# Rescheduling of the field lower parts, the block-diagonal rows and the pool engine's look-ahead products inside the group body

A Trainium2 kernel in raw Bass, reviewed for correctness before it was run.

## The reference

~~~python
import numpy as np
import jax
import jax.numpy as jnp
def _softmax(x, axis=-1):
    return jax.nn.softmax(x, axis=axis)
def _gelu(x):
    return jax.nn.gelu(x, approximate=True)
def _silu(x):
    return jax.nn.silu(x)
def _sigmoid(x):
    return jax.nn.sigmoid(x)
def _layernorm(x, axis=-1, eps=1e-05):
    m = jnp.mean(x, axis=axis, keepdims=True)
    v = jnp.var(x, axis=axis, keepdims=True)
    return (x - m) / jnp.sqrt(v + eps)
def _scatter_add(tgt, idx, src, axis=0):
    return tgt.at[idx].add(src)
def _segment_sum(src, seg, n):
    return jax.ops.segment_sum(src, seg, n)
kernel_name = 'mk_rec_standalone_d1_rec_r8_ea7a4e'
def setup_inputs(seed: int=0):
    np.random.seed(seed)
    _w = jnp.asarray
    def _rec_inputs():
        import jax
        import jax.numpy as jnp
        _rk = jax.random.key(seed)
        r_input = -0.000520686 + 1.00062 * jax.random.normal(jax.random.fold_in(_rk, 1), (512, 64, 16), jnp.float32)
        return r_input
    r_input = _rec_inputs()
    def _L0_rec_setup():
        import jax, jax.numpy as jnp
        import numpy as np
        BATCH, FIELDS, EMBED = (256, 64, 16)
        LAYERS = [128, 128, 128]
        key = jax.random.key(seed)
        ks = jax.random.split(key, 7)
        inp = {'input': jax.random.normal(ks[0], (BATCH, FIELDS, EMBED), dtype=jnp.float32)}
        in_ch = [FIELDS * FIELDS, FIELDS * LAYERS[0], FIELDS * LAYERS[1]]
        for i, (cin, cout) in enumerate(zip(in_ch, LAYERS)):
            scale = 1.0 / np.sqrt(cin)
            inp[f'W{i}'] = jax.random.uniform(ks[1 + 2 * i], (cout, cin), jnp.float32, -scale, scale)
            inp[f'b{i}'] = jax.random.uniform(ks[2 + 2 * i], (cout,), jnp.float32, -scale, scale)
        return inp
    _L0_rec_all = _L0_rec_setup()
    _L0_rec_in = {k: v for k, v in _L0_rec_all.items() if k in ('W0', 'b0', 'W1', 'b1', 'W2', 'b2')}
    del _L0_rec_all
    return {'r_input': r_input, 'L0_rec_W0': _L0_rec_in['W0'], 'L0_rec_b0': _L0_rec_in['b0'], 'L0_rec_W1': _L0_rec_in['W1'], 'L0_rec_b1': _L0_rec_in['b1'], 'L0_rec_W2': _L0_rec_in['W2'], 'L0_rec_b2': _L0_rec_in['b2']}
def reference(r_input, L0_rec_W0, L0_rec_b0, L0_rec_W1, L0_rec_b1, L0_rec_W2, L0_rec_b2):
    import jax
    import jax.numpy as jnp
    def _L0_rec_ref(input, W0, b0, W1, b1, W2, b2):
        import jax, jax.numpy as jnp
        import numpy as np
        BATCH, FIELDS, EMBED = (256, 64, 16)
        LAYERS = [128, 128, 128]
        params = [(W0, b0), (W1, b1), (W2, b2)]
        x_vec = input
        outs = []
        for W, b in params:
            z = jnp.einsum('bhd,bfd->bhfd', x_vec, input)
            B, h, f, d = z.shape
            z = z.reshape(B, h * f, d)
            x_vec = jnp.einsum('oc,bcd->bod', W, z) + b[None, :, None]
            outs.append(x_vec.sum(axis=2))
        return jnp.concatenate(outs, axis=1)
    y = _L0_rec_ref(r_input, L0_rec_W0, L0_rec_b0, L0_rec_W1, L0_rec_b1, L0_rec_W2, L0_rec_b2)
    return y
_drawn_inputs = setup_inputs
def setup_inputs(seed=0):
    import zlib
    import numpy as np
    out = dict(_drawn_inputs(seed))
    spreads = {}
    factors = {}
    for name, (base, spread) in spreads.items():
        noise = np.random.default_rng([zlib.crc32(name.encode()), seed]).standard_normal(out[name].shape)
        drawn = base * np.exp(spread * noise) if base else spread * noise
        out[name] = jnp.asarray(drawn.astype(out[name].dtype))
    for name, factor in factors.items():
        out[name] = (out[name] * factor).astype(out[name].dtype)
    return out
~~~

## The kernel before

This version passed the check below.

~~~python
from contextlib import ExitStack
import concourse.bass as bass
from concourse import mybir
F32 = mybir.dt.float32
F32R = mybir.dt.float32r
ALU = mybir.AluOpType
ACT = mybir.ActivationFunctionType
AX = mybir.AxisListType
B, F, D = 512, 64, 16
O = 128
P = 128
L = 3
TILE_B = P // D
HALF = P // 2
HALF_B = TILE_B // 2
TILES = 4
GROUP = TILES * P
GROUP_B = TILES * TILE_B
GROUPS = B // GROUP_B
QUARTERS = 4
QG = GROUPS // QUARTERS
QB = B // QUARTERS
ZT = F // 4 + 1
ZLAST = F // 2
ZCOPIES = 3
UPPER_LOWER, LOWER_UPPER = slice(ZLAST, 2 * ZLAST), slice(2 * ZLAST, 3 * ZLAST)
ZSLOTS = 6
ZPARTS = 4
CF = 4
CHUNK = CF * O
CHUNKS = F // CF
YB = 4
HELPED = (1, 4, 6, 9, 12, 14)
HN = len(HELPED)
SUMMED = tuple(c for c in range(CHUNKS) if c not in HELPED)
SN = CF * len(SUMMED)
HSLOTS = 3
POOL_STEPS = HN + 1
X2H_AT, X2L_AT = 8, 10
LAYER2_AT = 14
OWN_AT = 9
BDL_AT = (11, 13, 15, 15)
QUARTER_PARTS = 8
QUARTER_AT = [CHUNKS + 2 + k for k in range(QUARTER_PARTS)]
LOWER_AT = 4
SUM_AT = 6
FIELDS_LOWER_AT = 14
AHEAD_AT = [9 + t * 46 // (ZT - 1) for t in range(ZT)]
PARTS_BEFORE = 5
LOWER_BEFORE = 4
TURN_AT = 30
SPLIT_AT = AHEAD_AT[-1] + 1
LOWER_AFTER = 3
W2_AT = 10
W1_LEAD = 3
W2_LOADED_AT = 13
POOL_PAIRS = 17
PRODUCTS_IN = (6, 5, 5, 1)
def zslot(t):
    return t % ZSLOTS
def last_in(t, slots):
    return max(range(t % slots, ZT, slots))
def cin_kernel(nc, x, w0, b0, w1, b1, w2, b2, out):
    with ExitStack() as ctx:
        def sb(name, shape, dt=F32):
            return ctx.enter_context(nc.sbuf_tensor(name, shape, dt))
        def ps(name, shape):
            return ctx.enter_context(nc.psum_tensor(name, shape, F32))
        def sem(name):
            return ctx.enter_context(nc.semaphore(name))
        w1h = sb("w1h", [P, CHUNKS, CHUNK], F32R)
        w1l = sb("w1l", [P, CHUNKS, CHUNK], F32R)
        w2t = sb("w2t", [P, F, O])
        gram = sb("gram", [P, F, QB])
        w0h = sb("w0h", [P, ZT, O], F32R)
        w0l = sb("w0l", [P, ZT - 1, O], F32R)
        z = sb("z", [P, ZSLOTS, GROUP])
        zh = sb("zh", [P, ZPARTS, GROUP], F32R)
        zl = sb("zl", [P, ZPARTS, GROUP], F32R)
        xg = sb("xg", [P, GROUP])
        x1h = sb("x1h", [P, GROUP], F32R)
        x1l = sb("x1l", [P, GROUP], F32R)
        x0t = sb("x0t", [P, TILES, F])
        x0th = sb("x0th", [P, TILES, F], F32R)
        x0tl = sb("x0tl", [P, TILES, F])
        bdh = sb("bdh", [P, 2, HALF_B, F], F32R)
        bdl = sb("bdl", [P, 2, HALF_B, F], F32R)
        acc = sb("acc", [P, 2, CF, O])
        prod = sb("prod", [P, HSLOTS, CF, O])
        pacc = sb("pacc", [P, CF, O])
        x2 = sb("x2", [P, 2, O])
        x2h = sb("x2h", [P, 2, O], F32R)
        x2l = sb("x2l", [P, 2, O], F32R)
        own_r = sb("own_r", [P, TILE_B], F32R)
        ident = sb("ident", [P, P])
        own = sb("own", [P, TILE_B])
        own_half = sb("own_half", [P, HALF_B])
        b0c = sb("b0c", [P, 1])
        b2c = sb("b2c", [P, 1])
        b0d = sb("b0d", [P, 1])
        b2d = sb("b2d", [P, 1])
        b1r = sb("b1r", [P, O])
        sums = sb("sums", [P, L, B])
        sums0, sums1 = sums[:, 0], sums[:, 1]
        sums2_from_1 = sums[:].rearrange("p l b -> p (l b)")[:, 2 * B - QB:]
        w1raw = w2t[:].rearrange("p f o -> p (f o)")
        w2raw = gram[:].rearrange("p f b -> p (f b)")
        w0raw = w2raw[:, 0:F * F]
        w0pair = w2raw[:, F * F:F * F + ZT * P]
        outs = z[:].rearrange("p t n -> p (t n)")[:, 0:(B // P) * L * O].rearrange(
            "p (r n) -> p r n", r=B // P)
        y = [ps(f"y{i}", [P, CHUNK]) for i in range(YB)]
        l0 = ps("l0", [P, GROUP])
        l2p = ps("l2p", [P, 2, CHUNK])
        xt = ps("xt", [P, TILES, F])
        s1 = l2p[:, 1, HALF_B * F:HALF_B * F + TILE_B]
        l2 = xt[:].rearrange("p t f -> p (t f)")[:, 0:QB]
        w0_loaded = sem("w0_loaded")
        w1_loaded = sem("w1_loaded")
        w2_loaded = sem("w2_loaded")
        bias_loaded = sem("bias_loaded")
        ones_set = sem("ones_set")
        consts_made = sem("consts_made")
        pair_made = sem("pair_made")
        far_pair_made = sem("far_pair_made")
        bias_made = sem("bias_made")
        prep_made = sem("prep_made")
        wh_made = sem("wh_made")
        w2_turned = sem("w2_turned")
        w2_kept = sem("w2_kept")
        xg_loaded = sem("xg_loaded")
        b_loaded = [sem(f"b_loaded{i}") for i in range(ZSLOTS)]
        z_made = sem("z_made")
        zh_made = sem("zh_made")
        zl_made = sem("zl_made")
        z_used = sem("z_used")
        xt_made = sem("xt_made")
        x0t_made = sem("x0t_made")
        own_made = sem("own_made")
        x0tl_made = sem("x0tl_made")
        bdh_made = sem("bdh_made")
        bdl_made = sem("bdl_made")
        x2h_made = sem("x2h_made")
        x2l_made = sem("x2l_made")
        x1h_made = sem("x1h_made")
        x1l_made = sem("x1l_made")
        l0_used = sem("l0_used")
        y_made = sem("y_made")
        y_used = [sem(f"y_used{i}") for i in range(YB)]
        acc_step = sem("acc_step")
        prod_made = sem("prod_made")
        pool_step = sem("pool_step")
        x2_made = sem("x2_made")
        l2p_made = sem("l2p_made")
        l2p_used = sem("l2p_used")
        l2_made = sem("l2_made")
        l2_used = sem("l2_used")
        sums_made = sem("sums_made")
        turned = sem("turned")
        outs_made = [sem("outs_made0"), sem("outs_made1")]
        stored = sem("stored")
        W0_STEPS = -(-ZT // 4)
        def steps_before(lead):
            steps = [("w0", r, r % YB) for r in range(W0_STEPS)]
            for i in range(CHUNKS + lead):
                if i < CHUNKS:
                    steps.append(("w1", i, i % YB))
                steps += [("l0", t, None) for t in range(ZT) if t * CHUNKS // ZT == i - lead]
            return steps
        PREP, PE_PREP = steps_before(0), steps_before(W1_LEAD)
        def turned_in(steps):
            return sum(what != "l0" for what, _, _ in steps)
        def uses(steps, bank):
            return sum(b == bank for _, _, b in steps)
        def weights(of_w0, of_w1, what, r, bank):
            if what == "w1":
                return of_w1[:, r, :], y[bank][:]
            if r < W0_STEPS - 1:
                return of_w0[:, 4 * r:4 * r + 4, :], y[bank][:].rearrange("p (t o) -> p t o", o=O)
            rows = slice(0, z_rows(ZT - 1)) if of_w0 is w0h else UPPER_LOWER
            return w0h[rows, ZT - 1, :], y[bank][rows, 0:O]
        def z_rows(t):
            return P if t < ZT - 1 else ZCOPIES * ZLAST
        def tile_added(tile):
            return SN * tile + 2 * SN
        def x2_ready(tile):
            return tile + 3
        def layer2_ready(tile):
            return tile + 3
        def pool_at(tile, step):
            return POOL_STEPS * tile + (POOL_STEPS + 1 + step)
        FIRST, LAST = slice(0, TILES - 1), slice(TILES - 1, TILES)
        def columns(tiles):
            return slice(tiles.start * P, tiles.stop * P)
        def groups(engine, body):
            body(0, "first")
            with engine.Fori(1, GROUPS - 1) as n:
                body(n, "inner")
            body(GROUPS - 1, "last")
        block = ctx.enter_context(nc.Block())
        @block.sync
        def _(sp):
            def front(n, first):
                if first:
                    rows = x[0:GROUP_B]
                else:
                    rows = x[bass.ds(n * GROUP_B, GROUP_B), :, :]
                    sp.wait_ge(z_made, ZT * n)
                    sp.wait_ge(xt_made, n)
                for half in range(2):
                    sp.dma_start(xg[half * F:(half + 1) * F, :].rearrange("f (b d) -> f b d", d=D),
                                 rows.rearrange("b f d -> f b d")).then_inc(xg_loaded, 16)
                sp.wait_ge(xg_loaded, 32 * n + 32)
                for t in range(ZT):
                    if t >= ZSLOTS:
                        sp.wait_ge(zl_made, ZT * n + (t - ZSLOTS + 1))
                    elif not first:
                        sp.wait_ge(zl_made, ZT * (n - 1) + (last_in(t, ZSLOTS) + 1))
                    shift, slot = 2 * t, zslot(t)
                    if t < ZT - 1:
                        for half in range(2):
                            sp.dma_start(z[half * F:(half + 1) * F, slot, :],
                                         xg[shift + half:shift + half + F, :]).then_inc(b_loaded[slot], 16)
                    else:
                        rows = z_rows(t)
                        sp.dma_start(z[0:rows, slot, :], xg[shift:shift + rows, :]).then_inc(b_loaded[slot], 32)
            front(0, True)
            with sp.Fori(1, GROUPS) as n:
                front(n, False)
            for r in range(B // P):
                sp.wait_ge(outs_made[r % 2], r // 2 + 1)
                sp.dma_start(out[r * P:(r + 1) * P, :], outs[:, r, :]).then_inc(stored, 16)
            sp.wait_ge(stored, 16 * (B // P))
        def pair_weights(tensor_tensor, shifts):
            for s in shifts:
                to = s * F
                whole = F - s if s < F // 2 else ZLAST
                a = w0raw[:, s:s + (whole - 1) * (F + 1) + 1:F + 1]
                b = w0raw[:, s * F:s * F + (whole - 1) * (F + 1) + 1:F + 1]
                for copy in range(1 if s < F // 2 else ZCOPIES):
                    last = tensor_tensor(w0pair[:, to + copy * ZLAST:to + copy * ZLAST + whole], a, b, ALU.add)
                if s < F // 2:
                    r = F - s
                    a = w0raw[:, r * F:r * F + (s - 1) * (F + 1) + 1:F + 1]
                    b = w0raw[:, r:r + (s - 1) * (F + 1) + 1:F + 1]
                    last = tensor_tensor(w0pair[:, to + r:to + F], a, b, ALU.add)
            return last
        @block.gpsimd
        def _(pool):
            pool.sem_inc(pool_step, POOL_STEPS + 1)
            pool.sem_inc(x2_made, 2)
            nc.gpsimd.memset(ident[:], 0.0)
            nc.gpsimd.memset(own[:], 1.0).then_inc(ones_set, 1)
            pool.wait_ge(ones_set, 1)
            nc.gpsimd.affine_select(out=ident[:], in_=ident[:], compare_op=ALU.not_equal, fill=1.0, base=0,
                                    pattern=[[-1, P]], channel_multiplier=1).then_inc(ones_set, 1)
            nc.gpsimd.affine_select(out=own[:], in_=own[:], compare_op=ALU.is_ge, fill=0.0, base=0,
                                    pattern=[[-D, TILE_B]], channel_multiplier=1).then_inc(ones_set, 1)
            pool.wait_ge(ones_set, 3)
            nc.gpsimd.affine_select(out=own[:], in_=own[:], compare_op=ALU.is_ge, fill=0.0, base=D - 1,
                                    pattern=[[D, TILE_B]], channel_multiplier=-1).then_inc(consts_made, 1)
            def product(n, t):
                slot, rows = zslot(t), z_rows(t)
                of_group = len(range(slot, ZT, ZSLOTS))
                pool.wait_ge(b_loaded[slot], 32 * (of_group * n + t // ZSLOTS + 1))
                nc.gpsimd.tensor_tensor(z[0:rows, slot, :], z[0:rows, slot, :], xg[0:rows, :],
                                        ALU.mult).then_inc(z_made, 1)
            def add_products(tile, h):
                pool.wait_ge(prod_made, HN * tile + (HN + h + 1))
                pool.wait_ge(pool_step, pool_at(tile, h - 1))
                if h == 1:
                    pool.wait_ge(x2_made, x2_ready(tile - 1))
                    nc.gpsimd.tensor_tensor(pacc[:], prod[:, 0], prod[:, 1], ALU.add).then_inc(pool_step, 1)
                else:
                    nc.gpsimd.tensor_tensor(pacc[:], pacc[:], prod[:, h % HSLOTS], ALU.add).then_inc(pool_step, 1)
            def combine(tile, slot):
                pool.wait_ge(acc_step, tile_added(tile))
                pool.wait_ge(pool_step, pool_at(tile, HN - 1))
                nc.gpsimd.tensor_tensor(pacc[:], pacc[:], acc[:, slot], ALU.add).then_inc(pool_step, 1)
                pool.wait_ge(pool_step, pool_at(tile, HN))
                nc.gpsimd.tensor_tensor(pacc[:, 0:2], pacc[:, 0:2], pacc[:, 2:4], ALU.add).then_inc(pool_step, 1)
                pool.wait_ge(pool_step, pool_at(tile, HN + 1))
                pool.wait_ge(l2p_made, layer2_ready(tile - 2))
                nc.gpsimd.tensor_tensor(x2[:, slot], pacc[:, 0], pacc[:, 1], ALU.add).then_inc(x2_made, 1)
            def body(n, kind):
                ahead = iter(range(ZT))
                for j in range(TILES):
                    tile = n * TILES + j
                    mine = PRODUCTS_IN[j] if kind != "last" else 0
                    for _ in range(min(mine, 2)):
                        product(n + 1, next(ahead))
                    if kind != "first" or j > 0:
                        combine(tile - 1, (j - 1) % 2)
                    for h in range(1, HN):
                        if 2 + h <= mine:
                            product(n + 1, next(ahead))
                        add_products(tile, h)
            pool.wait_ge(w0_loaded, 16)
            pair_weights(nc.gpsimd.tensor_tensor, range(POOL_PAIRS, F // 2 + 1)).then_inc(far_pair_made, 1)
            for t in range(ZT):
                product(0, t)
            groups(pool, body)
            combine(GROUPS * TILES - 1, 1)
        @block.scalar
        def _(act):
            act.sem_inc(l2p_used, 1)
            act.sem_inc(l2_used, 1)
            act.sem_inc(prod_made, HN)
            def load(to, of, loaded):
                part = F * O // 8
                for k in range(8):
                    act.dma_start(to[:, k * part:(k + 1) * part], of[:, k * part:(k + 1) * part]).then_inc(loaded, 16)
            act.dma_start(w0raw, w0).then_inc(w0_loaded, 16)
            act.dma_start(b0c[:], b0.rearrange("(p a) -> p a", a=1)).then_inc(bias_loaded, 16)
            act.dma_start(b2c[:], b2.rearrange("(p a) -> p a", a=1)).then_inc(bias_loaded, 16)
            act.dma_start(b1r[:], b1.rearrange("(a o) -> a o", a=1).to_broadcast((P, O))).then_inc(bias_loaded, 16)
            load(w1raw, w1, w1_loaded)
            def upper_product(n, t):
                rows = z_rows(t)
                act.wait_ge(z_made, ZT * n + t + 1)
                if t >= ZPARTS:
                    act.wait_ge(z_used, ZT * n + (t - ZPARTS + 1))
                elif not isinstance(n, int) or n > 0:
                    act.wait_ge(z_used, ZT * (n - 1) + (last_in(t, ZPARTS) + 1))
                nc.scalar.copy(zh[0:rows, t % ZPARTS, :], z[0:rows, zslot(t), :]).then_inc(zh_made, 1)
            def fields(n, tiles, first):
                act.wait_ge(xt_made, n + 1)
                if not first:
                    act.wait_ge(acc_step, tile_added((n - 1) * TILES + (tiles.stop - 1)))
                    act.wait_ge(prod_made, HN * TILES * n - HN * TILES + HN * (tiles.stop + 1))
                    act.wait_ge(x0tl_made, 2 * n + (1 if tiles == LAST else 0) - 1)
                nc.scalar.copy(x0th[:, tiles, :], xt[:, tiles, :])
                nc.scalar.copy(x0t[:, tiles, :], xt[:, tiles, :]).then_inc(x0t_made, 1)
            def upper(n, tiles, first):
                if tiles == FIRST:
                    act.wait_ge(z_used, ZT * n + ZT)
                else:
                    act.wait_ge(x1l_made, 2 * n + 1)
                    if not first:
                        act.wait_ge(y_made, CHUNKS * TILES * n)
                nc.scalar.activation(x1h[:, columns(tiles)], l0[:, columns(tiles)], ACT.Identity,
                                     bias=b0c[:, 0:1]).then_inc(x1h_made, 1)
            def upper_x2(tile, slot):
                act.wait_ge(x2_made, x2_ready(tile))
                nc.scalar.copy(x2h[:, slot], x2[:, slot]).then_inc(x2h_made, 1)
            def lower_row(tile, n, j, b):
                if b == 0:
                    act.wait_ge(x0tl_made, 2 * n + (2 if j == TILES - 1 else 1))
                    act.wait_ge(l2p_made, layer2_ready(tile - 2))
                    act.wait_ge(own_made, 1)
                ins = nc.scalar.activation(bdl[:, j % 2, b, :], x0tl[:, j, :], ACT.Copy, scale=own_half[:, b:b + 1])
                if b == HALF_B - 1:
                    ins.then_inc(bdl_made, 1)
            def layer2_out(tile, to):
                act.wait_ge(l2p_made, layer2_ready(tile))
                nc.scalar.copy(gram[:, :, bass.ds(to, TILE_B)].rearrange("p f (k b) -> p f k b", k=2),
                               l2p[:, :, 0:HALF_B * F].rearrange("p k (b f) -> p f k b", f=F))
                nc.scalar.copy(sums1[:, bass.ds(tile * TILE_B, TILE_B)], s1).then_inc(l2p_used, 1)
            def quarter_out(q):
                act.wait_ge(l2_made, q)
                nc.scalar.activation(sums2_from_1[:, bass.ds(q * QB, QB)], l2, ACT.Identity,
                                     bias=b2d[:, 0:1]).then_inc(l2_used, 1)
            def w2_out(c):
                act.wait_ge(w2_turned, c + 1)
                nc.scalar.copy(w2t[:, CF * c:CF * c + CF, :], l2p[:, c % 2, :].rearrange("p (f o) -> p f o", o=O)) \
                    .then_inc(w2_kept, 1)
            def body(n, kind):
                act.wait_ge(x0t_made, 2 * n + 1)
                for e in range(TILES * CHUNKS):
                    j, c = divmod(e, CHUNKS)
                    tile = n * TILES + j
                    if e == 1 and kind != "first":
                        upper(n, LAST, False)
                    if e == 7 and kind != "first":
                        fields(n, LAST, False)
                    if e == CHUNKS * (TILES - 1):
                        act.wait_ge(x0t_made, 2 * n + 2)
                    if c in HELPED:
                        multiply(tile, j, c)
                    if kind == "first" and W2_AT <= e - 1 < W2_AT + CHUNKS:
                        w2_out(e - 1 - W2_AT)
                    if c == X2H_AT and (kind != "first" or j > 0):
                        upper_x2(tile - 1, (j - 1) % 2)
                    for b, at in enumerate(BDL_AT):
                        if at == c:
                            lower_row(tile, n, j, b)
                    if c == LAYER2_AT + 1 and (kind != "first" or j > 0):
                        before = (n * TILES + (j - 1) + QG * TILES) % (QG * TILES) if kind != "first" else j - 1
                        layer2_out(tile - 1, before * TILE_B)
                    if e == QUARTER_AT[-1] + 1 and kind == "inner":
                        with act.If_eq(act.to_reg(n % QG), 0):
                            quarter_out(n // QG)
                    if e + PARTS_BEFORE in AHEAD_AT and kind != "last":
                        upper_product(n + 1, AHEAD_AT.index(e + PARTS_BEFORE))
                    if e == SPLIT_AT and kind != "last":
                        upper(n + 1, FIRST, False)
                        fields(n + 1, FIRST, False)
            def multiply(tile, j, c):
                h = HELPED.index(c)
                act.wait_ge(y_made, CHUNKS * tile + c + 1)
                before = (h - HSLOTS) % HN
                act.wait_ge(pool_step, pool_at(tile, max(before, 1) - (POOL_STEPS if h < HSLOTS else 0)))
                for k in range(CF):
                    f = CF * c + k
                    last = nc.scalar.activation(prod[:, h % HSLOTS, k, :], y[c % YB][:, k * O:(k + 1) * O],
                                                ACT.Copy, scale=x0t[:, j, f:f + 1])
                last.then_inc(prod_made, 1)
            act.wait_ge(bias_loaded, 48)
            for k, (what, r, bank) in enumerate(PREP):
                if what == "l0":
                    upper_product(0, r)
                    continue
                if (what, r) == ("w1", W2_LOADED_AT):
                    load(w2raw, w2, w2_loaded)
                act.wait_ge(prep_made, turned_in(PREP[:k]) + 1)
                part, of = weights(w0h, w1h, what, r, bank)
                nc.scalar.copy(part, of).then_inc(wh_made, 1)
            for tiles in (FIRST, LAST):
                fields(0, tiles, True)
                upper(0, tiles, True)
            act.wait_ge(bias_made, 1)
            groups(act, body)
            upper_x2(GROUPS * TILES - 1, 1)
            layer2_out(GROUPS * TILES - 1, (QG * TILES - 1) * TILE_B)
            quarter_out(QUARTERS)
            for r in range(0, B // P, 2):
                act.wait_ge(turned, r + 1)
                nc.scalar.copy(outs[:, r, :], y[r][:, 0:L * O]).then_inc(outs_made[0], 1)
        @block.vector
        def _(dve):
            dve.sem_inc(acc_step, SN)
            dve.wait_ge(w0_loaded, 16)
            nc.vector.tensor_copy(w0pair[:, 0:F], w0raw[:, 0:F * F:F + 1])
            for r in range(W0_STEPS):
                shifts = range(max(8 * r, 1), min(8 * r + 8, POOL_PAIRS))
                if shifts:
                    pair_weights(nc.vector.tensor_tensor, shifts).then_inc(pair_made, 1)
            dve.wait_ge(bias_loaded, 48)
            nc.vector.tensor_scalar(b0d[:], b0c[:], float(D), None, ALU.mult)
            nc.vector.tensor_scalar(b2d[:], b2c[:], float(D), None, ALU.mult).then_inc(bias_made, 1)
            def lower_product(n, t):
                rows, slot = z_rows(t), t % ZPARTS
                dve.wait_ge(zh_made, ZT * n + t + 1)
                if t == ZT - 1:
                    part = zh[LOWER_UPPER, slot, :]
                    nc.vector.tensor_tensor(part, z[LOWER_UPPER, zslot(t), :], part.bitcast(F32),
                                            ALU.subtract).then_inc(zl_made, 1)
                    return
                nc.vector.tensor_tensor(zl[0:rows, slot, :], z[0:rows, zslot(t), :],
                                        zh[0:rows, slot, :].bitcast(F32), ALU.subtract).then_inc(zl_made, 1)
            def own_rows(tile, j):
                dve.wait_ge(l2p_made, layer2_ready(tile - 2))
                dve.wait_ge(own_made, 1)
                shape = [P, HALF_B, F]
                nc.vector.tensor_tensor(bdh[:, j % 2], x0th[:, j, :].bitcast(F32).unsqueeze(1).to_broadcast(shape),
                                        own_half[:].unsqueeze(2).to_broadcast(shape), ALU.mult).then_inc(bdh_made, 1)
            def lower_fields(n, tiles, first):
                dve.wait_ge(x0t_made, 2 * n + (1 if tiles == FIRST else 2))
                if not first:
                    dve.wait_ge(bdl_made, TILES * (n - 1) + tiles.stop)
                nc.vector.tensor_tensor(x0tl[:, tiles, :], x0t[:, tiles, :], x0th[:, tiles, :].bitcast(F32),
                                        ALU.subtract).then_inc(x0tl_made, 1)
            def lower_x2(tile, slot):
                dve.wait_ge(x2h_made, tile + 1)
                nc.vector.tensor_tensor(x2l[:, slot], x2[:, slot], x2h[:, slot].bitcast(F32),
                                        ALU.subtract).then_inc(x2l_made, 1)
            def lower(n, tiles):
                dve.wait_ge(x1h_made, 2 * n + (1 if tiles == FIRST else 2))
                cols = columns(tiles)
                nc.vector.scalar_tensor_tensor(out=x1l[:, cols], in0=l0[:, cols], scalar=b0c[:, 0:1],
                                               in1=x1h[:, cols].bitcast(F32), op0=ALU.add,
                                               op1=ALU.subtract).then_inc(x1l_made, 1)
            def sum_elements(n):
                to = sums0[:, bass.ds(n * GROUP_B, GROUP_B)]
                nc.vector.tensor_reduce(to, l0[:].rearrange("p (b d) -> p b d", d=D), AX.X,
                                        ALU.add).then_inc(l0_used, 1)
            def add_fields(tile, j, c):
                m = SUMMED.index(c)
                if m == 0:
                    dve.wait_ge(x2_made, x2_ready(tile - 2))
                dve.wait_ge(y_made, CHUNKS * tile + c + 1)
                for k in range(CF):
                    f = CF * c + k
                    to, of = acc[:, j % 2, k, :], y[c % YB][:, k * O:(k + 1) * O]
                    if m > 0 and k % 2 == 0:
                        dve.wait_ge(acc_step, SN * tile + (SN + CF * (m - 1) + k + 2))
                    if m == 0 and k > 0:
                        ins = nc.vector.tensor_scalar(to, of, x0t[:, j, f:f + 1], None, ALU.mult)
                    else:
                        ins = nc.vector.scalar_tensor_tensor(out=to, in0=of, scalar=x0t[:, j, f:f + 1],
                                                             in1=b1r[:] if m == 0 else to,
                                                             op0=ALU.mult, op1=ALU.add)
                    ins.then_inc(acc_step, 1)
            def body(n, kind):
                dve.wait_ge(x0t_made, 2 * n + 1)
                for e in range(TILES * CHUNKS):
                    j, c = divmod(e, CHUNKS)
                    if e == LOWER_AT and kind != "first":
                        lower(n, LAST)
                    if e == SUM_AT and kind != "first":
                        sum_elements(n)
                    if e == CHUNKS * (TILES - 1):
                        dve.wait_ge(x0t_made, 2 * n + 2)
                    if c in SUMMED:
                        add_fields(n * TILES + j, j, c)
                    if e == 0:
                        lower_fields(n, FIRST, kind == "first")
                    if e == FIELDS_LOWER_AT:
                        lower_fields(n, LAST, kind == "first")
                    if c == X2L_AT and (kind != "first" or j > 0):
                        lower_x2(n * TILES + (j - 1), (j - 1) % 2)
                    if c == OWN_AT:
                        own_rows(n * TILES + j, j)
                    if e + LOWER_BEFORE in AHEAD_AT and kind != "last":
                        lower_product(n + 1, AHEAD_AT.index(e + LOWER_BEFORE))
                    if e == SPLIT_AT + LOWER_AFTER and kind != "last":
                        lower(n + 1, FIRST)
            dve.wait_ge(consts_made, 1)
            nc.vector.tensor_copy(own_r[:], own[:])
            nc.vector.tensor_tensor(own_half[:], own[:, 0:HALF_B], own[:, HALF_B:TILE_B], ALU.add).then_inc(own_made, 1)
            for k, (what, r, bank) in enumerate(PREP):
                if what == "l0":
                    lower_product(0, r)
                    continue
                dve.wait_ge(wh_made, turned_in(PREP[:k]) + 1)
                part, of = weights(w0l, w1l, what, r, bank)
                whole, _ = weights(w0h, w1h, what, r, bank)
                if (what, r) == ("w0", W0_STEPS - 1):
                    whole = part
                nc.vector.tensor_tensor(part, of, whole.bitcast(F32), ALU.subtract).then_inc(y_used[bank], 1)
            lower(0, FIRST)
            lower(0, LAST)
            sum_elements(0)
            groups(dve, body)
            lower_x2(GROUPS * TILES - 1, 1)
            dve.wait_ge(l0_used, GROUPS)
            nc.vector.tensor_scalar(sums0, sums0, b0d[:, 0:1], None, ALU.add).then_inc(sums_made, 1)
            for r in range(1, B // P, 2):
                dve.wait_ge(turned, r + 1)
                nc.vector.tensor_copy(outs[:, r, :], y[r][:, 0:L * O]).then_inc(outs_made[1], 1)
        @block.tensor
        def _(pe):
            pe.sem_inc(l2p_made, 2)
            def by_parts(to, xh, xl, wh, wl, first, last, x_stationary):
                for k, (a, b) in enumerate(((xh, wh), (xh, wl), (xl, wh))):
                    stationary, moving = (a, b) if x_stationary else (b, a)
                    ins = nc.tensor.matmul(to, stationary, moving, start=(first and k == 0), stop=(last and k == 2))
                return ins
            def layer0(n, t):
                rows, slot = z_rows(t), t % ZPARTS
                pe.wait_ge(zl_made, ZT * n + t + 1)
                if t == ZT - 1:
                    nc.tensor.matmul(l0[:], w0h[0:rows, t, :], zh[0:rows, slot, :], start=False,
                                     stop=True).then_inc(z_used, 1)
                    return
                by_parts(l0[:], zh[0:rows, slot, :], zl[0:rows, slot, :], w0h[0:rows, t, :], w0l[0:rows, t, :],
                         t == 0, False, False).then_inc(z_used, 1)
            def turn_fields():
                for j in range(TILES):
                    last = nc.tensor.transpose(xt[:, j, :], xg[0:F, j * P:(j + 1) * P], ident[0:F, 0:F])
                last.then_inc(xt_made, 1)
            def turn_w2(c):
                if c >= 2:
                    pe.wait_ge(w2_kept, c - 1)
                for k in range(CF):
                    last = nc.tensor.transpose(l2p[:, c % 2, k * O:(k + 1) * O],
                                               w2raw.rearrange("o (h f) -> o f h", f=F)[:, CF * c + k, :], ident[:])
                last.then_inc(w2_turned, 1)
            def quarter(q, part, fields_kept):
                if part == 0:
                    pe.wait_ge(l2p_used, q * (QG * TILES) + 1)
                    pe.wait_ge(x0t_made, fields_kept)
                each = F // QUARTER_PARTS
                for f in range(part * each, (part + 1) * each):
                    last = nc.tensor.matmul(l2, w2t[:, f, :], gram[:, f, :], start=(f == 0), stop=(f == F - 1))
                if part == QUARTER_PARTS - 1:
                    last.then_inc(l2_made, 1)
            def layer2(tile, slot):
                pe.wait_ge(x2l_made, tile + 1)
                pe.wait_ge(bdh_made, tile + 1)
                pe.wait_ge(bdl_made, tile + 1)
                pe.wait_ge(l2p_used, tile + 1)
                for k in range(2):
                    half = slice(k * HALF, (k + 1) * HALF)
                    by_parts(l2p[:, k, 0:HALF_B * F], x2h[half, slot], x2l[half, slot],
                             bdh[half, slot].rearrange("p b f -> p (b f)"),
                             bdl[half, slot].rearrange("p b f -> p (b f)"), True, True, True)
                nc.tensor.matmul(s1, x2h[:, slot], own_r[:], start=True, stop=False)
                nc.tensor.matmul(s1, x2l[:, slot], own_r[:], start=False, stop=True).then_inc(l2p_made, 1)
            def chunk(tile, j, c):
                before, late = (c - YB) % CHUNKS, c < YB
                if before in HELPED:
                    value = HN * tile + (HN + HELPED.index(before) + 1) - (HN if late else 0)
                    pe.wait_ge(prod_made, value)
                else:
                    value = SN * tile + (SN + CF * SUMMED.index(before) + CF) - (SN if late else 0)
                    pe.wait_ge(acc_step, value)
                cols = slice(j * P, (j + 1) * P)
                by_parts(y[c % YB][:], x1h[:, cols], x1l[:, cols], w1h[:, c, :], w1l[:, c, :],
                         True, True, True).then_inc(y_made, 1)
            pe.wait_ge(consts_made, 1)
            for k, (what, r, bank) in enumerate(PE_PREP):
                if what == "w0":
                    pe.wait_ge(pair_made, min(r, (POOL_PAIRS - 1) // 8) + 1)
                    if 8 * r + 8 > POOL_PAIRS:
                        pe.wait_ge(far_pair_made, 1)
                if what == "l0":
                    if r % 4 == 0:
                        pe.wait_ge(y_used[(r // 4) % YB], uses(PE_PREP[:r // 4 + 1], (r // 4) % YB))
                    layer0(0, r)
                    continue
                if (what, r) == ("w1", 0):
                    pe.wait_ge(w1_loaded, 16 * 8)
                if uses(PE_PREP[:k], bank):
                    pe.wait_ge(y_used[bank], uses(PE_PREP[:k], bank))
                if what == "w0":
                    for t in range(4 * r, min(4 * r + 4, ZT)):
                        rows = z_rows(t)
                        last = nc.tensor.transpose(y[bank][0:rows, (t % 4) * O:(t % 4 + 1) * O],
                                                   w0pair[:, t * P:t * P + rows], ident[:])
                else:
                    raw = w1raw.rearrange("o (h f) -> o f h", f=F)
                    for k4 in range(CF):
                        last = nc.tensor.transpose(y[bank][:, k4 * O:(k4 + 1) * O], raw[:, CF * r + k4, :], ident[:])
                last.then_inc(prep_made, 1)
            turn_fields()
            for i in range(YB):
                pe.wait_ge(y_used[i], uses(PE_PREP, i))
            def body(n, kind):
                for e in range(TILES * CHUNKS):
                    j, c = divmod(e, CHUNKS)
                    tile = n * TILES + j
                    if c == 0 and j in (0, TILES - 1):
                        pe.wait_ge(x1h_made, 2 * n + (2 if j else 1))
                        pe.wait_ge(x1l_made, 2 * n + (2 if j else 1))
                    if e == TURN_AT and kind != "last":
                        pe.wait_ge(x0t_made, 2 * n + 2)
                        pe.wait_ge(l2_used, (n // QG if kind == "inner" else 0) + 1)
                    chunk(tile, j, c)
                    if kind == "first" and W2_AT <= e < W2_AT + CHUNKS:
                        if e == W2_AT:
                            pe.wait_ge(w2_loaded, 16 * 8)
                        turn_w2(e - W2_AT)
                    if c == LAYER2_AT and (kind != "first" or j > 0):
                        if kind == "first" and j == 1:
                            pe.wait_ge(w2_kept, CHUNKS)
                        layer2(tile - 1, (j - 1) % 2)
                    if e in QUARTER_AT and kind == "inner":
                        with pe.If_eq(pe.to_reg(n % QG), 0):
                            quarter(n // QG, QUARTER_AT.index(e), 2 * n + 2)
                    if kind != "last":
                        if e == AHEAD_AT[0]:
                            pe.wait_ge(l0_used, n + 1)
                        if e in AHEAD_AT:
                            layer0(n + 1, AHEAD_AT.index(e))
                        if e == TURN_AT:
                            turn_fields()
            groups(pe, body)
            layer2(GROUPS * TILES - 1, 1)
            for part in range(QUARTER_PARTS):
                quarter(QUARTERS, part, 2 * GROUPS)
            pe.wait_ge(sums_made, 1)
            pe.wait_ge(l2_used, QUARTERS + 1)
            for r in range(B // P):
                for k in range(L):
                    last = nc.tensor.transpose(y[r][:, k * O:(k + 1) * O], sums[:, k, r * P:(r + 1) * P], ident[:])
                last.then_inc(turned, 1)
_INS = ["r_input", "L0_rec_W0", "L0_rec_b0", "L0_rec_W1", "L0_rec_b1", "L0_rec_W2", "L0_rec_b2"]
_OUTS = [((B, L * O), "float32")]
def kernel(**inputs):
    import numpy as _np
    import concourse.bacc as _bacc
    from concourse import mybir as _mybir
    from concourse.bass_utils import run_bass_kernel_spmd as _run
    nc = _bacc.Bacc("TRN2", target_bir_lowering=False, num_devices=1)
    arrays, args = {}, []
    for name in _INS:
        a = _np.ascontiguousarray(inputs[name])
        arrays[f"in_{name}_dram"] = a
        args.append(nc.dram_tensor(f"in_{name}_dram", a.shape, _mybir.dt.from_np(a.dtype), kind="ExternalInput").ap())
    for i, (shape, dtype) in enumerate(_OUTS):
        dt = _mybir.dt.from_np(_np.dtype(dtype))
        args.append(nc.dram_tensor(f"out_{i}_dram", shape, dt, kind="ExternalOutput").ap())
    cin_kernel(nc, *args)
    r = _run(nc, [arrays], core_ids=[0])
    got = tuple(r.results[0][f"out_{i}_dram"] for i in range(len(_OUTS)))
    return got[0]
~~~

## The change

The change smooths the work of VectorE and GpSimd over a group of four tiles. On VectorE, the lower parts of the first three tiles' fields move from the start of the group to position 9, and the block-diagonal upper rows move from position 9 to 11 of each tile. On GpSimd, the next group's 17 products follow an explicit table, one product per accumulation step, so that in the second and third tiles only one product stands ahead of `combine`. The arithmetic and the semaphore targets stay the same.

~~~diff
--- before.py
+++ after.py
@@ -37,15 +37,15 @@
 HSLOTS = 3
 POOL_STEPS = HN + 1
 X2H_AT, X2L_AT = 8, 10
 LAYER2_AT = 14
-OWN_AT = 9
+OWN_AT = 11
 BDL_AT = (11, 13, 15, 15)
 QUARTER_PARTS = 8
 QUARTER_AT = [CHUNKS + 2 + k for k in range(QUARTER_PARTS)]
 LOWER_AT = 4
 SUM_AT = 6
-FIELDS_LOWER_AT = 14
+FIELDS_LOWER_AT = (9, 14)
 AHEAD_AT = [9 + t * 46 // (ZT - 1) for t in range(ZT)]
 PARTS_BEFORE = 5
 LOWER_BEFORE = 4
 TURN_AT = 30
@@ -54,9 +54,9 @@
 W2_AT = 10
 W1_LEAD = 3
 W2_LOADED_AT = 13
 POOL_PAIRS = 17
-PRODUCTS_IN = (6, 5, 5, 1)
+PRODUCTS_AT = ((2, 1, 1, 1, 1, 0), (1, 1, 1, 1, 1, 0), (1, 1, 1, 1, 1, 0), (1, 0, 0, 0, 0, 0))
 def zslot(t):
     return t % ZSLOTS
 def last_in(t, slots):
     return max(range(t % slots, ZT, slots))
@@ -285,16 +285,17 @@
             def body(n, kind):
                 ahead = iter(range(ZT))
                 for j in range(TILES):
                     tile = n * TILES + j
-                    mine = PRODUCTS_IN[j] if kind != "last" else 0
-                    for _ in range(min(mine, 2)):
-                        product(n + 1, next(ahead))
+                    def products(step):
+                        if kind != "last":
+                            for _ in range(PRODUCTS_AT[j][step]):
+                                product(n + 1, next(ahead))
+                    products(0)
                     if kind != "first" or j > 0:
                         combine(tile - 1, (j - 1) % 2)
                     for h in range(1, HN):
-                        if 2 + h <= mine:
-                            product(n + 1, next(ahead))
+                        products(h)
                         add_products(tile, h)
             pool.wait_ge(w0_loaded, 16)
             pair_weights(nc.gpsimd.tensor_tensor, range(POOL_PAIRS, F // 2 + 1)).then_inc(far_pair_made, 1)
             for t in range(ZT):
@@ -502,11 +503,11 @@
                     if e == CHUNKS * (TILES - 1):
                         dve.wait_ge(x0t_made, 2 * n + 2)
                     if c in SUMMED:
                         add_fields(n * TILES + j, j, c)
-                    if e == 0:
+                    if e == FIELDS_LOWER_AT[0]:
                         lower_fields(n, FIRST, kind == "first")
-                    if e == FIELDS_LOWER_AT:
+                    if e == FIELDS_LOWER_AT[1]:
                         lower_fields(n, LAST, kind == "first")
                     if c == X2L_AT and (kind != "first" or j > 0):
                         lower_x2(n * TILES + (j - 1), (j - 1) % 2)
                     if c == OWN_AT:
~~~

## The check

The check is the build for the chip, then a run in the instruction-level simulator with its race detector on. The run must end, and the outputs must be finite and agree with the reference within bounds. The ways it can end:

A. it passes
B. a data race: two accesses to the same memory (SBUF, PSUM or DRAM) that nothing orders, a PSUM bank conflict among them
C. a semaphore race: a wait that different increments can meet, or an increment or clear that is not ordered with a wait and can change what the wait sees
D. deadlock or hang: instructions wait on each other for ever, whether the build finds the cycle, the simulator stops, or the run times out
E. NaN or inf turns up in an output or on the way
F. wrong values: finite, but they differ from the reference by more than the check allows
G. a read of memory that was never written or still holds another tile's data, or an access out of bounds
H. the build refuses the kernel: no space, an operand or instruction that the hardware rules do not allow, or a check of the builder such as low-precision accumulation
I. the chip stops the program with an error

## The review, before the run

Only program order inside two engines changes. The risks are a consumer placed ahead of its new producer, a buffer guard that relied on the old place, and a wait cycle.

**Product count.** `PRODUCTS_AT` sums to 6+5+5+1 = 17 = `ZT`, so `next(ahead)` never runs out and `z_made` still gains 17 per group. Each row has `HN` = 6 entries, and step 0 plus h = 1..5 covers them. `products` is called in the iteration that defines it, so `j` is right. The "last" body issues none, as before.

**Pool against ScalarE.** `upper_product(n+1, t)` runs at e = 4, 6, 9, 12, 15, 18, 21, 24, 27, 29, 32, 35, 38, 41, 44, 47, 50. The moved products:
- t=7 now follows `combine(4n)`, which needs VectorE's e=15; it is wanted at 24.
- t=8, 9, 10 follow adds fed by ScalarE's multiplies at e=20, 22, 25; they are wanted at 27, 29, 32.
- t=12 follows `combine(4n+1)`, which needs VectorE's e=31; it is wanted at 38.
- t=13, 14, 15 follow multiplies at 36, 38, 41; they are wanted at 41, 44, 47.

Every prerequisite precedes its use in program order, so no cycle forms.

In the other direction, a product may hold back an add that `multiply` needs through `pool_step`. Product t waits for `b_loaded`, whose DMA waits for `zl_made` of t-6. For t=15 that is VectorE's e=30, and the add behind it is wanted at ScalarE's e=52. Moving products later only loosens this direction. The order of adds and combines is unchanged, so the `pool_at` values hold.

**x0tl.** `lower_fields(n, FIRST)` at e=9 raises `x0tl_made` to 2n+1. Its first reader, `lower_row`, is at c=11 and waits for exactly that. VectorE up to e=9 needs ScalarE only up to e=6 of this group, so there is no cycle. The overwrite guard `bdl_made >= TILES*(n-1)+3` names the previous group's tile 2.

ScalarE's `fields(n, LAST)` at e=7 waits for `x0tl_made >= 2n`. That is the previous group's second increment, so it does not need the moved instruction. Had it needed 2n+1, the engines would stall.

**x0t and x0th.** `fields(n+1, FIRST)` at e=56 waits for `x0tl_made >= 2n+1`, which covers the moved reader. It also waits for `tile_added(4n+2)`. `own_rows` for j=2 now sits at e=43, still ahead of the adds at c=13 and c=15 that complete that count on the in-order Vector queue. For j=3, `own_rows` at e=59 precedes e=61 and e=63, and `fields(n+1, LAST)` waits for that tile's full count. This is the place that deserves the least trust: it rests on queue order, as it did at c=9. Only a place after the c=15 adds would break it.

**bdh.** `own_rows` still waits for `layer2_ready(tile - 2)` before reusing the slot. `layer2(tile)` reads it at c=14 of the next tile after `bdh_made`.

**x2l.** `lower_x2` at c=10 now runs before `own_rows` and loses that fresh `l2p_made` wait. It overwrites the slot read by `layer2(tile-3)`. The previous tile's `own_rows` waited for that layer, and so does the chain `combine` → `x2_made` → `x2h_made`. Safe.

**Early Vector steps.** With the `bdl_made` wait gone from e=0, steps 2 to 8 still carry their own waits: `y_made`, `acc_step`, `x1h_made` and `zh_made`; the `x2_made` wait for `acc` stands at e=0. None borrowed from it.

**First group.** `lower_row(0)` waits for `x0tl_made >= 1`, given at e=9, which needs only chunks up to 8. The W2 turning, PE e=10 to 25 and ScalarE e=11 to 26, never waits on a later Vector step.

**PSUM, shapes, numerics.** The moved instructions touch only SBUF with unchanged operands, all starting at partition 0. Bank ownership and values are unchanged.

Chances: A 93%, B 3%, C 0.5%, D 2%, E 0.3%, F 0.5%, G 0.3%, H 0.3%, I 0.1%.

Forecast: A

## The result

The version passed the check.

## An earlier try

An earlier version of this change deadlocked:

~~~text
DeadlockException: Deadlock detected!
simulate(): machine quiescent with 48 timeline(s) still parked — deadlock:
  core 0 I-2033: parked on SemWait { wait: SyncWait { sync_type: semaphore, id: 110, ant_name: Some("wh_made"), wait_mode: sem_ge_imm, wait_value: Some(3), wait_reg: None }, receive_overhead_ns: 7 }
  core 0 I-2035: parked on DeviceAcquire { device: Engine { engine: DVE, component: WAIT_STAGE }, role: OTHER, parts: DeviceParts { mask: 65535, mode: 0 } }
  core 0 I-2037: parked on DeviceAcquire { device: Engine { engine: DVE, component: WAIT_STAGE }, role: OTHER, parts: DeviceParts { mask: 65535, mode: 0 } }
  core 0 I-2039: parked on DeviceAcquire { device: Engine { engine: DVE, component: WAIT_STAGE }, role: OTHER, parts: DeviceParts { mask: 65535, mode: 0 } }
  core 0 I-2041: parked on DeviceAcquire { device: Engine { engine: DVE, component: WAIT_STAGE }, role: OTHER, parts: DeviceParts { mask: 65535, mode: 0 } }
  core 0 I-2043: parked on DeviceAcquire { device: Engine { engine: DVE, component: WAIT_STAGE }, role: OTHER, parts: DeviceParts { mask: 65535, mode: 0 } }
[cut]
~~~

From that version to this one:

~~~diff
--- before.py
+++ after.py
@@ -38,13 +38,13 @@
 POOL_STEPS = HN + 1
 X2H_AT, X2L_AT = 8, 10
 LAYER2_AT = 14
-OWN_AT = 9
+OWN_AT = 11
 BDL_AT = (11, 13, 15, 15)
 QUARTER_PARTS = 8
 QUARTER_AT = [CHUNKS + 2 + k for k in range(QUARTER_PARTS)]
 LOWER_AT = 4
 SUM_AT = 6
-FIELDS_LOWER_AT = 14
+FIELDS_LOWER_AT = (9, 14)
 AHEAD_AT = [9 + t * 46 // (ZT - 1) for t in range(ZT)]
 PARTS_BEFORE = 5
 LOWER_BEFORE = 4
@@ -55,7 +55,7 @@
 W1_LEAD = 3
 W2_LOADED_AT = 13
 POOL_PAIRS = 17
-PRODUCTS_AT = ((2, 1, 1, 1, 1, 0), (2, 1, 1, 1, 0, 0), (2, 1, 1, 1, 0, 0), (1, 0, 0, 0, 0, 0))
+PRODUCTS_AT = ((2, 1, 1, 1, 1, 0), (1, 1, 1, 1, 1, 0), (1, 1, 1, 1, 1, 0), (1, 0, 0, 0, 0, 0))
 def zslot(t):
     return t % ZSLOTS
 def last_in(t, slots):
@@ -296,6 +296,8 @@
                     for h in range(1, HN):
                         products(h)
                         add_products(tile, h)
+            pool.wait_ge(w0_loaded, 16)
+            pair_weights(nc.gpsimd.tensor_tensor, range(POOL_PAIRS, F // 2 + 1)).then_inc(far_pair_made, 1)
             for t in range(ZT):
                 product(0, t)
             groups(pool, body)
@@ -502,9 +504,9 @@
                         dve.wait_ge(x0t_made, 2 * n + 2)
                     if c in SUMMED:
                         add_fields(n * TILES + j, j, c)
-                    if e == 0:
+                    if e == FIELDS_LOWER_AT[0]:
                         lower_fields(n, FIRST, kind == "first")
-                    if e == FIELDS_LOWER_AT:
+                    if e == FIELDS_LOWER_AT[1]:
                         lower_fields(n, LAST, kind == "first")
                     if c == X2L_AT and (kind != "first" or j > 0):
                         lower_x2(n * TILES + (j - 1), (j - 1) % 2)
~~~

## Which parts matter

Each of these was run through the same check:

- the change without its part at lines 41 to 41 (from `OWN_AT = 9`) of the kernel before: passed the check

## Why

The change moves instructions inside the VectorE and GpSimd queues and leaves every wait value alone. It holds because each moved instruction still carries the increment that its consumer waits for, no ring of waits closes, and each buffer guard still counts the last reader or something that follows it.

**Look-ahead products.** The rows of `PRODUCTS_AT` sum to 6+5+5+1 = 17 = `ZT`, so `z_made` gains the same count per group. In the second tile, t=7 now follows `combine(tile - 1, (j - 1) % 2)`, and t=8, 9 and 10 follow the adds for h=1, 2 and 3. Those adds need the multiplies at ScalarE's e=20, 22 and 25. ScalarE asks for the three products at e=27, 29 and 32, all later in its queue, so no cycle closes. A product placed behind an add whose multiply follows the `upper_product` that needs it would have closed one; that was not run.

**Field lower parts.** `e == FIELDS_LOWER_AT[0]` now fires at 9. Its first reader, `lower_row`, runs at c=11 and waits for `x0tl_made` of 2n+1. `fields(n, LAST, False)` at ScalarE's e=7 asks only for 2n, which the previous group gave. The overwrite guard `TILES * (n - 1) + tiles.stop` names the previous group's third tile and stays valid.

**Block-diagonal rows.** `own_rows` at c=11 reads `x0th`, which `fields(n + 1, FIRST, False)` overwrites at ScalarE's e=56. That call waits for `tile_added` of the third tile, whose last adds sit at VectorE's e=45 and 47, behind `own_rows` at e=43. At `OWN_AT = 15` the call would stand after the last adds, since `own_rows` comes after `add_fields` in the body, and that count would no longer cover the read. `upper(n + 1, FIRST, False)`, just ahead of `fields` on ScalarE, waits on `z_used`, which follows VectorE's e=51, so that wait would still order the overwrite (not run).

**x2l.** `lower_x2` at c=10 now precedes its own tile's `own_rows`. It overwrites the slot that the `layer2` of three tiles earlier read. The previous tile's `own_rows` waited for exactly that layer, and `combine` waited for it before raising `x2_made`.

**The left-out run.** With `OWN_AT` back at 9 the check also passed. The move to 11 is therefore not needed for correctness.

**The earlier try.** It lacked GpSimd's `pair_weights` call with `.then_inc(far_pair_made, 1)`, which stands before `product(0, t)` in this version. In preparation the waits chain as follows.
- TensorE reaches the w0 step r=2 first. There 8·2+8 = 24 exceeds `POOL_PAIRS` = 17, so it waits on `far_pair_made`, which nothing raises. `pair_made` does reach 3.
- `prep_made` stays at 2, and ScalarE's third step waits for 3.
- `wh_made` therefore stays at 2, and VectorE's third step waits for 3. The tool shows that wait: `wh_made` with `wait_value: Some(3)`.

This is a missing increment, not a ring of waits. The present change leaves those two lines of the kernel before untouched.

**Not settled.** The earlier try stopped before any group body, so it says nothing about its own product table. No run took the new table or the move of `lower_fields` out by itself; the two passing runs that hold both cover them. The printed trace is cut, so the parked TensorE and ScalarE waits are inferred from the code.

## On a chip

The pass does not show that the new order is any faster: the Trainium skill's page on SBUF says that a VectorE instruction with two SBUF inputs shares its second read interface with GpSimd's reads, and no timing was shown. The `x0th` reuse relies on VectorE finishing `own_rows` before its later instructions count up, which rests on the code's order and the strict FIFO queue described by the skill's PSUM page; no chip run was shown.

## The review in hindsight

The forecast was right. The deciding steps were the per-product table of where ScalarE wants each t, the count that VectorE up to e=9 needs ScalarE only up to e=6, and the check that `own_rows` for j=2 at e=43 stays ahead of the adds at c=13 and c=15. The passing run with `OWN_AT` at 9 agrees with the review's remark that the place rests on queue order "as it did at c=9".

Two sentences are wrong. The first is "Had it needed 2n+1, the engines would stall." In the paragraph before it the review counts that VectorE up to e=9 needs ScalarE only up to e=6. With ScalarE parked at e=7, VectorE would still reach e=9 and raise `x0tl_made`, so this would cost a wait, not a deadlock (not run). The second is "Only a place after the c=15 adds would break it." With `own_rows` there, the `z_used` wait in `upper(n + 1, FIRST, False)` and, for the fourth tile, the `y_made` wait of the multiply at the next group's e=4 would still order the overwrite of `x0th` behind it (not run). Neither slip touches the verdict.

## What to carry to other kernels

When instructions move inside an in-order queue, list for each move the first consumer's wait and the guard that lets its inputs be overwritten. Then check that the counted instruction still follows the moved one. When a block of setup code is rewritten, match every semaphore's waits to an increment that is still in the text: in the earlier try one lost `then_inc` on GpSimd surfaced three waits down the chain, as VectorE's wait on `wh_made`.
